# A change to a kernel

A Trainium2 kernel in raw Bass for eight cores. Each change is traced through the code before it is run; then its result is given, and at the end why.

## The kernel

This version passes the check below. Parts that the changes do not touch are left out, as marked.

~~~python
import math
import contextlib
import numpy as np
import ml_dtypes
import concourse.bass as bass
import concourse.mybir as mybir
from concourse.bass_utils import run_bass_kernel_spmd
F32 = mybir.dt.float32
BF16 = mybir.dt.bfloat16
U8 = mybir.dt.uint8
Alu = mybir.AluOpType
Act = mybir.ActivationFunctionType
AX = mybir.AxisListType.X
BF = ml_dtypes.bfloat16
DM, NST, NH, IF, T = 1024, 16, 16, 2816, 2048
NT = T // 128
HF = T // 2
RIEMANN = (14.134725142, 21.022039639, 25.01085758, 30.424876126, 32.935061588,
           37.586178159, 40.918719012, 43.327073281, 48.005150881, 49.773832478,
           52.970321478, 56.446247697, 59.347044003, 60.831778525, 65.112544048,
           67.079810529, 69.546401711, 72.067157674, 75.704690699, 77.144840069,
           79.33737502, 82.910380854, 84.735492981, 87.425274613, 88.809111208,
           92.491899271, 94.651344041, 95.870634228, 98.831194218, 101.317851006,
           103.72553804, 105.446623052)
TWO_PI = 2.0 * math.pi
TURN_HI = 6.28125
TURN_LO = TWO_PI - TURN_HI
TO_WHOLE = 1.5 * 2.0 ** 23
PI_LOW = 3.1415925
CONST_VALS = [1e-5, -0.5, math.pi / 2, -1.0, 1.0, 2.0, 0.0, 1e-30]
def host_constants():
# ... lines 32 to 46 left out
    c["iv_col"] = np.ascontiguousarray(np.tile(inv_freq, 4)[:, None])
# ... lines 48 to 53 left out
def qk_perm():
    perm = np.arange(3072)
    for sec in range(2):
        for h in range(NH):
            base = sec * 1024 + h * 64
            perm[base:base + 64] = base + np.concatenate([np.arange(0, 64, 2), np.arange(1, 64, 2)])
    return perm
# ... lines 61 to 88 left out
INPUT_SPECS = [
# ... lines 90 to 98 left out
DRAM_SPECS = [
    ("c_scr", (16, T), BF16), ("x2_scr", (T, DM), F32), ("xq_scr", (T, DM), BF16),
    ("cos_scr", (NH, 2, 32, T), BF16), ("sin_scr", (NH, 2, 32, T), BF16),
    ("wg_scr", (IF, DM), BF16), ("wu_scr", (IF, DM), BF16), ("wd_scr", (DM, IF), BF16),
    ("hq_scr", (T, IF), BF16),
]
K = 1024
SBUF_MAP = [
# ... lines 107 to 121 left out
    ("cosb", 128, 2 * T, BF16, 177 * K), ("sinb", 128, 2 * T, BF16, 185 * K), ("nsinb", 128, 2 * T, BF16, 193 * K),
    ("diag0", 128, 16 * HF, BF16, 44 * K), ("xp_s", 128, 2 * HF, F32, 76 * K), ("diag1", 128, 16 * HF, BF16, 100 * K),
    ("C_b", 128, 16 * HF, BF16, 132 * K), ("h_s", 128, 3 * HF, F32, 164 * K), ("dA_s", 128, 3 * HF, BF16, 176 * K),
    ("hc_s", 128, 5 * HF, BF16, 182 * K), ("u_b", 128, HF, BF16, 192 * K), ("uT_s", 128, 2 * HF, BF16, 194 * K),
# ... lines 126 to 141 left out
ARENA = 207 * K + 512
WPIECES = ([("w_gate", nt, 0, 1024) for nt in range(22)] + [("w_up", nt, 0, 1024) for nt in range(22)]
           + [("w_down", nt, o, min(1024, IF - o)) for nt in range(8) for o in (0, 1024, 2048)])
WSCR = {"w_gate": "wg_scr", "w_up": "wu_scr", "w_down": "wd_scr"}
NSLICES = [(i * 512, 512) for i in range(5)] + [(2560, 256)]
CALLS = [("xn", i, 0, DM) for i in range(NT)] + WPIECES
NQ = len(CALLS)
QH, KD = NQ, 24
class Prog:
    def __init__(self, nc, es):
        self.nc, self.es, self.sems = nc, es, {}
        self.d = {}
        for nm, sh, dt in INPUT_SPECS:
            self.d[nm] = nc.dram_tensor(nm, list(sh), dt, kind="ExternalInput").ap()
        self.d["out"] = nc.dram_tensor("out", [T, DM], F32, kind="ExternalOutput").ap()
        for nm, sh, dt in DRAM_SPECS:
            self.d[nm] = nc.dram_tensor(nm, list(sh), dt, kind="Internal").ap()
        base = nc.sbuf_base + (-nc.sbuf_base) % 32
        es.enter_context(nc.sbuf_tensor("arena", [128, ARENA], U8))
        self.t = {nm: nc.alloc_sbuf_tensor_at(nm, [p, w], dt, offset=base + off) for nm, p, w, dt, off in SBUF_MAP}
        self.ps = es.enter_context(nc.psum_tensor("ps", [128, 4096], F32))
        self.fences = {}
    def bank(self, i, n=1):
        return self.ps[:, i * 512:(i + n) * 512]
    def sem(self, name):
        if name not in self.sems:
            self.sems[name] = self.es.enter_context(self.nc.semaphore(name))
        return self.sems[name]
    def fence(self, e, who):
        k = self.fences[who] = self.fences.get(who, 0) + 1
        e.drain().then_inc(self.sem("stage_done"), 1)
        e.wait_ge(self.sem("stage_done"), 5 * k)
def slot(tile, i, w):
    return tile[:, i * w:(i + 1) * w]
CONST_ACT = [("cvals", "c_cv"), ("ls_col", "c_ls"), ("iv_col", "c_iv"), ("ident_bf16", "c_identb"), ("a_log", "w_acol")]
CONST_SP = [("ident_f32", "c_identf"), ("mneg", "c_mneg"), ("ones2", "c_ones2"), ("ones128", "c_ones128"),
            ("ones_row", "c_ones"), ("d_col", "w_dcol"), ("b_dt_col", "w_bdt")]
N_ACT, N_SP = 16 * len(CONST_ACT), 16 * len(CONST_SP)
def const_scalar(P, act):
    t = P.t
    for nm, tile in CONST_ACT:
        act.dma_start(out=t[tile][:], in_=P.d[nm]).then_inc(P.sem("const_in"), 16)
    act.dma_start(out=t["posb"][:], in_=P.d["pos"].broadcast_to([128, T])).then_inc(P.sem("pos_in"), 16)
    act.wait_ge(P.sem("const_in"), N_ACT)
    act.activation(t["rp_sc"][:, 0:4], t["c_ls"][:], Act.Exp).then_inc(P.sem("rp_scale"), 1)
    act.activation(t["w_acol"][:], t["w_acol"][:], Act.Exp).then_inc(P.sem("a_exp"), 1)
def const_sync(P, sp):
    for nm, tile in CONST_SP:
        sp.dma_start(out=P.t[tile][:], in_=P.d[nm]).then_inc(P.sem("const_sp"), 16)
def const_gpsimd(P, pool):
    t = P.t
    pool.dma_start(out=t["w_xpb"][:].rearrange("p (c m) -> p c m", c=8),
                   in_=P.d["w_xproj"].rearrange("(c p) m -> p c m", p=128)).then_inc(P.sem("const_cast"), 16)
    pool.dma_start(out=t["w_dtt"][:], in_=P.d["w_dt_t"]).then_inc(P.sem("const_cast"), 16)
    pool.dma_start(out=t["bias_b"][:], in_=P.d["bias_ri"]).then_inc(P.sem("const_cast"), 16)
    pool.wait_ge(P.sem("core_in"), 32)
def angle_vector(P, dve, q):
    t = P.t
    th, kt = t["th"][:], t["kt"][:]
    r, a = t["red"][:, 0:T], t["red"][:, T:2 * T]
    if q == 0:
        dve.wait_ge(P.sem("const_in"), N_ACT)
        dve.wait_ge(P.sem("pos_in"), 16)
        dve.wait_ge(P.sem("rp_scale"), 1)
    dve.tensor_scalar(th, t["posb"][:], t["c_iv"][:, 0:1], t["rp_sc"][:, q:q + 1], Alu.mult, Alu.mult)
    dve.drain()
    dve.tensor_scalar(kt, th, 1.0 / TWO_PI, TO_WHOLE, Alu.mult, Alu.add)
    dve.drain()
    dve.tensor_scalar(kt, kt, TO_WHOLE, None, Alu.subtract)
    dve.drain()
    dve.scalar_tensor_tensor(th, kt, -TURN_HI, th, Alu.mult, Alu.add)
    dve.drain()
    if q >= 1:
        dve.wait_ge(P.sem("tab_done"), 3 * q)
    dve.scalar_tensor_tensor(r, kt, -TURN_LO, th, Alu.mult, Alu.add)
    dve.drain()
    dve.tensor_scalar(r, r, PI_LOW, -PI_LOW, Alu.min, Alu.max)
    dve.drain()
    dve.scalar_tensor_tensor(a, r, -1.0, r, Alu.mult, Alu.max).then_inc(P.sem("angle_done"), 1)
def tables_scalar(P, act, q):
    t = P.t
    r, a = t["red"][:, 0:T], t["red"][:, T:2 * T]
    act.wait_ge(P.sem("angle_done"), q + 1)
    if q >= 2:
        act.wait_ge(P.sem(f"tab_out{q % 2}"), 256 * (q // 2))
    act.activation(slot(t["cosb"], q % 2, T), a, Act.Sin, bias=math.pi / 2, scale=-1.0).then_inc(P.sem("tab_done"), 1)
    act.activation(slot(t["sinb"], q % 2, T), r, Act.Sin).then_inc(P.sem("tab_done"), 1)
    act.activation(slot(t["nsinb"], q % 2, T), r, Act.Sin, scale=-1.0).then_inc(P.sem("tab_done"), 1)
def tables_sync(P, sp, q):
    s = q % 2
    for i, (scr, tile, halves) in enumerate((("cos_scr", "cosb", (0, 1)), ("sin_scr", "sinb", (1,)),
                                             ("sin_scr", "nsinb", (0,)))):
        sp.wait_ge(P.sem("tab_done"), 3 * q + i + 1)
        for b in halves:
            for h in range(4):
                sp.dma_start(out=P.d[scr][4 * q + h, b],
                             in_=slot(P.t[tile], s, T)[32 * h:32 * h + 32, :]).then_inc(P.sem(f"tab_out{s}"), 16)
def tt_matrix(P, e, i, acc, tmp, done):
    g1, g2 = P.t["g1"], P.t["g2"]
    def outer(out, c):
        a = g1[:, i * 512 + c * 128:i * 512 + (c + 1) * 128].rearrange("p (b o) -> p b o", o=1)
        b = g2[:, i * 64 + c * 16:i * 64 + (c + 1) * 16].rearrange("p (o e) -> p o e", o=1)
        e.tensor_tensor(P.t[out][:].rearrange("p (b e) -> p b e", e=16), a.broadcast_to([128, 128, 16]),
                        b.broadcast_to([128, 128, 16]), Alu.mult)
    outer(acc, 0)
    for c in range(1, 4):
        e.drain()
        outer(tmp, c)
        e.drain()
        last = e.tensor_tensor(P.t[acc][:], P.t[acc][:], P.t[tmp][:], Alu.add)
    last.then_inc(P.sem(done), 1)
def tt_scalar(P, act):
    act.wait_ge(P.sem("mr_done"), 1)
    act.copy(P.t["wr_m"][:], P.t["mr_acc"][:])
    act.wait_ge(P.sem("mi_done"), 1)
    act.copy(P.t["wi_m"][:], P.t["mi_acc"][:])
    act.activation(P.t["wn_m"][:], P.t["mi_acc"][:], Act.Copy, scale=-1.0)
def stats_tile(P, dve, src, i):
    b6 = P.t["bn6"][:, (i % 2) * 12:(i % 2) * 12 + 12]
    dve.bn_stats(b6[:, 0:6], src[:, 0:512])
    dve.bn_stats(b6[:, 6:12], src[:, 512:1024])
    dve.drain()
    return dve.bn_aggr(P.t["mv"][:, 2 * i:2 * i + 2], b6)
def rstd_scalar(P, act, g, var_sem, done_sem):
    act.wait_ge(P.sem(var_sem), g + 1)
    act.activation(P.t["lnv"][:, 4 * g:4 * g + 4], P.t["mv"][:, 8 * g + 1:8 * g + 8:2], Act.Ln, bias=1e-5)
    act.drain()
    act.activation(P.t["rstd"][:, 4 * g:4 * g + 4], P.t["lnv"][:, 4 * g:4 * g + 4], Act.Exp,
                   scale=-0.5).then_inc(P.sem(done_sem), 1)
def lna_sync(P, sp):
    for i in range(NT):
        if i >= 8:
            sp.wait_ge(P.sem("lna_normed"), i - 7)
        sp.dma_start(out=slot(P.t["xa"], i % 8, DM),
                     in_=P.d["x"][i * 128:(i + 1) * 128, :]).then_inc(P.sem(f"xa_in{i % 8}"), 16)
        if i == 1:
            sp.dma_start(out=P.t["g1"][:], in_=P.d["g1rep"]).then_inc(P.sem("core_in"), 16)
            sp.dma_start(out=P.t["g2"][:], in_=P.d["g2rep"]).then_inc(P.sem("core_in"), 16)
        if i == 7:
            const_sync(P, sp)
    for g in range(4):
        tables_sync(P, sp, g)
        sp.wait_ge(P.sem("xp_evicted"), g + 1)
        sp.dma_start(out=P.d["c_scr"][:, g * 512:(g + 1) * 512],
                     in_=P.t["xpb"][80:96, g * 512:(g + 1) * 512]).then_inc(P.sem("bc_out"), 16)
    for s in range(2):
        sp.wait_ge(P.sem(f"tab_out{s}"), 512)
    sp.wait_ge(P.sem("const_sp"), N_SP)
def lna_vector(P, dve):
    for g in range(4):
        for i in range(4 * g, 4 * g + 4):
            dve.wait_ge(P.sem(f"xa_in{i % 8}"), 16 * (i // 8 + 1))
            last = stats_tile(P, dve, slot(P.t["xa"], i % 8, DM), i)
            if i % 4 == 3:
                last.then_inc(P.sem("lna_var"), 1)
            else:
                dve.drain()
        dve.wait_ge(P.sem("lna_rstd"), g + 1)
        for i in range(4 * g, 4 * g + 4):
            if i >= 4:
                dve.wait_ge(P.sem("lna_turned"), i - 3)
            dve.tensor_scalar(slot(P.t["xnb"], i % 4, DM), slot(P.t["xa"], i % 8, DM), P.t["mv"][:, 2 * i:2 * i + 1],
                              P.t["rstd"][:, i:i + 1], Alu.subtract, Alu.mult).then_inc(P.sem("lna_normed"), 1)
        angle_vector(P, dve, g)
    dve.wait_ge(P.sem("a_exp"), 1)
    dve.tensor_scalar(P.t["w_acol"][:], P.t["w_acol"][:], -1.0, None, Alu.mult)
def turn_tile(pe, bank, src, ident):
    for k in range(8):
        mm = pe.transpose(bank.bitcast(BF16)[:, k * 128:(k + 1) * 128], src[:, k * 128:(k + 1) * 128], ident)
    return mm
def lna_tensor(P, pe):
    t = P.t
    pe.wait_ge(P.sem("const_in"), N_ACT)
    pe.wait_ge(P.sem("const_cast"), 48)
    for i in range(NT):
        pe.wait_ge(P.sem("lna_normed"), i + 1)
        if i >= 2:
            pe.wait_ge(P.sem("lna_evicted"), i - 1)
        turn_tile(pe, P.bank(i % 2), slot(t["xnb"], i % 4, DM), t["c_identb"][:]).then_inc(P.sem("lna_turned"), 1)
        if i % 4 == 3:
            g = i // 4
            pe.wait_ge(P.sem("lna_evicted"), i + 1)
            if g >= 2:
                pe.wait_ge(P.sem("xp_evicted"), g - 1)
            for dc in range(8):
                mm = pe.matmul(P.bank(2 + g % 2)[0:96, :], t["w_xpb"][:, dc * 96:(dc + 1) * 96],
                               t["xnT"][:, dc * T + g * 512:dc * T + (g + 1) * 512], start=(dc == 0), stop=(dc == 7))
            mm.then_inc(P.sem("xp_mm"), 1)
            for tt in range(4 * g, 4 * g + 4):
                for dc in range(8):
                    mm = pe.matmul(P.bank(4)[:, tt * 16:(tt + 1) * 16],
                                   t["xnT"][:, dc * T + tt * 128:dc * T + (tt + 1) * 128],
                                   t["w_xpb"][:, dc * 96 + 64:dc * 96 + 80], start=(dc == 0), stop=(dc == 7))
            mm.then_inc(P.sem("btok_mm"), 1)
def lna_scalar(P, act):
    t = P.t
    for g in range(4):
        rstd_scalar(P, act, g, "lna_var", "lna_rstd")
        for i in range(4 * g, 4 * g + 4):
            act.wait_ge(P.sem("lna_turned"), i + 1)
            act.copy(t["xnT"][:].rearrange("p (c m) -> p c m", c=8)[:, :, i * 128:(i + 1) * 128],
                     P.bank(i % 2).bitcast(BF16).rearrange("p (c m) -> p c m", c=8)).then_inc(P.sem("lna_evicted"), 1)
        act.wait_ge(P.sem("xp_mm"), g + 1)
        act.copy(t["xpb"][:, g * 512:(g + 1) * 512], P.bank(2 + g % 2)[0:96, :]).then_inc(P.sem("xp_evicted"), 1)
        tables_scalar(P, act, g)
def btok_scalar(P, act):
    act.wait_ge(P.sem("btok_mm"), 4)
    act.copy(P.t["btok"][:], P.bank(4)[:, 0:256]).then_inc(P.sem("btok_done"), 1)
def diag_gpsimd(P, pool):
    pool.wait_ge(P.sem("btok_done"), 1)
    pool.wait_ge(P.sem("lna_normed"), NT)
    ident = P.t["c_identb"][:].rearrange("p (o c) -> p o c", o=1).broadcast_to([128, 16, 128])
    for j in range(8):
        b = P.t["btok"][:, j * 16:(j + 1) * 16].rearrange("p (n o) -> p n o", o=1).broadcast_to([128, 16, 128])
        pool.tensor_tensor(P.t["diag0"][:].rearrange("p (n j c) -> p n j c", n=16, j=8)[:, :, j, :], ident, b, Alu.mult)
def diag_tile(P, act, hf, i):
    n, j = i // 8, i % 8
    col = (8 * hf + j) * 16 + n
    return act.activation(P.t[f"diag{hf}"][:, i * 128:(i + 1) * 128], P.t["c_identb"][:], Act.Copy,
                          scale=P.t["btok"][:, col:col + 1])
def scan_sync(P, sp):
    for n in range(16):
        c_load(P, sp, 0, n)
    for u in range(8):
        x2_piece(P, sp, u)
    for n in range(16):
        c_load(P, sp, 1, n)
        if n == 7:
            x2_piece(P, sp, 8)
    for u in range(9, 16):
        x2_piece(P, sp, u)
        if u == 13:
            sp.wait_ge(P.sem("sc_dBx"), 128)
            for i in range(8):
                xc_load(P, sp, i)
    for u in range(14, 16):
        x2_store(P, sp, u)
    sp.wait_ge(P.sem("x2_out"), 16 * 16)
def c_load(P, sp, hf, n):
    if hf == 1:
        sp.wait_ge(P.sem("sc_hc"), 16 * 7 + n + 1)
    sp.dma_start(out=slot(P.t["C_b"], n, HF), in_=P.d["c_scr"][n:n + 1, hf * HF:(hf + 1) * HF].broadcast_to([128, HF])
                 ).then_inc(P.sem(f"bc_in{n}"), 16)
def x2_piece(P, sp, u):
    if u >= 2:
        x2_store(P, sp, u - 2)
        sp.wait_ge(P.sem("x2_out"), 16 * (u - 1))
    hf, dc = u // 8, u % 8
    sp.dma_start(out=slot(P.t["xp_s"], u % 2, HF).rearrange("p (j m) -> p j m", j=8),
                 in_=P.d["x"][hf * HF:(hf + 1) * HF, dc * 128:(dc + 1) * 128].rearrange("(j p) m -> p j m", p=128)
                 ).then_inc(P.sem(f"xp_in{u % 2}"), 16)
def xc_load(P, sp, i):
    sp.dma_start(out=slot(P.t["xc"], i % 8, DM),
                 in_=P.d["x2_scr"][i * 128:(i + 1) * 128, :]).then_inc(P.sem(f"xc_in{i % 8}"), 16)
def x2_store(P, sp, u):
    hf, dc = u // 8, u % 8
    sp.wait_ge(P.sem("sc_x2"), u + 1)
    sp.dma_start(out=P.d["x2_scr"][hf * HF:(hf + 1) * HF, dc * 128:(dc + 1) * 128].rearrange("(j p) m -> p j m", p=128),
                 in_=slot(P.t["xp_s"], u % 2, HF).rearrange("p (j m) -> p j m", j=8)).then_inc(P.sem("x2_out"), 16)
def scan_dt(P, pe, u):
    hf, dc = u // 8, u % 8
    if u >= 2:
        pe.wait_ge(P.sem("sc_x2"), u - 1)
    if u >= 1:
        pe.wait_ge(P.sem("sc_uT"), u)
    for k in range(2):
        mm = pe.matmul(P.bank(6 + k), P.t["w_dtt"][:, dc * 128:(dc + 1) * 128],
                       P.t["xpb"][0:64, hf * HF + k * 512:hf * HF + (k + 1) * 512], start=True, stop=True)
    mm.then_inc(P.sem("dt_mm"), 1)
def scan_uT(P, pe, u):
    pe.wait_ge(P.sem("sc_u"), u + 1)
    pe.wait_ge(P.sem("dt_pre"), u + 1)
    turn_tile(pe, P.bank(6), P.t["u_b"][:], P.t["c_identb"][:]).then_inc(P.sem("sc_uT_mm"), 1)
def scan_turn(P, pe, u):
    pe.wait_ge(P.sem("sc_z"), u + 1)
    pe.wait_ge(P.sem("sc_uT"), min(u + 2, 16))
    for j in range(8):
        mm = pe.transpose(P.ps[:, 6 * 512 + j * 128:6 * 512 + (j + 1) * 128], P.t["dz_s"][:, j * 128:(j + 1) * 128],
                          P.t["c_identf"][:])
    mm.then_inc(P.sem("sc_zt"), 1)
def scan_dbx(P, pe, s):
    u, n = s // 16, s % 16
    if n == 0:
        pe.wait_ge(P.sem("sc_uT"), u + 1)
        if u == 8:
            pe.wait_ge(P.sem("diag1_done"), 128)
    if s >= 2:
        pe.wait_ge(P.sem("sc_scan"), s - 1)
    for j in range(8):
        at = (s % 2) * HF + j * 128
        mm = pe.matmul(P.ps[:, at:at + 128], slot(P.t["uT_s"], u % 2, HF)[:, j * 128:(j + 1) * 128],
                       P.t[f"diag{u // 8}"][:, (n * 8 + j) * 128:(n * 8 + j + 1) * 128], start=True, stop=True)
    mm.then_inc(P.sem("sc_dBx"), 1)
def scan_sum(P, pe, s):
    pe.wait_ge(P.sem("sc_hc"), s + 1)
    for k in range(2):
        mm = pe.matmul(P.bank(4 + k), P.t["c_identb"][:], slot(P.t["hc_s"], s % 5, HF)[:, k * 512:(k + 1) * 512],
                       start=False, stop=(s % 16 == 15))
    mm.then_inc(P.sem("sc_sum"), 1)
def scan_bias(P, pe, u):
    dc = u % 8
    if u >= 1:
        pe.wait_ge(P.sem("sc_z"), u)
    for k in range(2):
        pe.matmul(P.bank(4 + k), P.t["bias_b"][:, dc * 128:(dc + 1) * 128], P.t["c_ones"][:], start=True, stop=False)
def scan_tt(P, pe, u, ic):
    hf, dc = u // 8, u % 8
    if ic < 4:
        m, col = ("wr_m", dc * 128) if dc < 4 else ("wi_m", (dc - 4) * 128)
    else:
        m, col = ("wn_m", dc * 128) if dc < 4 else ("wr_m", (dc - 4) * 128)
    for k in range(2):
        pe.matmul(P.bank(4 + k), P.t[m][:, (ic % 4) * 512 + col:(ic % 4) * 512 + col + 128],
                  P.t["xnT"][:, ic * T + hf * HF + k * 512:ic * T + hf * HF + (k + 1) * 512], start=False, stop=False)
def scan_tensor(P, pe):
    scan_dt(P, pe, 0)
    scan_uT(P, pe, 0)
    scan_dbx(P, pe, 0)
    scan_dbx(P, pe, 1)
    for s in range(256):
        u, n = s // 16, s % 16
        if s + 2 < 256:
            scan_dbx(P, pe, s + 2)
        if n == 3:
            if u >= 1:
                scan_turn(P, pe, u - 1)
            scan_bias(P, pe, u)
            scan_sum(P, pe, s - 3)
        if n == 6 and u < 15:
            scan_dt(P, pe, u + 1)
        if n == 12 and u < 15:
            scan_uT(P, pe, u + 1)
        if 4 <= n < 12:
            scan_tt(P, pe, u, n - 4)
        if n != 2 and s >= 2:
            scan_sum(P, pe, s - 2)
    scan_sum(P, pe, 254)
    scan_sum(P, pe, 255)
    scan_turn(P, pe, 15)
def scan_pre(P, act, u):
    dc = u % 8
    if u == 0:
        act.wait_ge(P.sem("b88_in"), 1)
    act.wait_ge(P.sem("dt_mm"), u + 1)
    if u >= 2:
        act.wait_ge(P.sem("sc_zt"), u - 1)
    act.activation(P.t["dz_s"][:], P.bank(6, 2), Act.Relu, bias=P.t["w_b88"][:, dc:dc + 1],
                   scale=-1.0).then_inc(P.sem("dt_pre"), 1)
    act.drain()
def scan_delta(P, act, u):
    act.activation(P.t["dz_s"][:], P.t["dz_s"][:], Act.Exp, bias=P.t["w_b88"][:, 8:9], scale=-1.0)
    act.drain()
    if u >= 2:
        act.wait_ge(P.sem("sc_u"), u - 1)
    act.activation(slot(P.t["delta_b"], u % 2, HF), P.t["dz_s"][:], Act.Ln, bias=1.0).then_inc(P.sem("dt_delta"), 1)
def scan_uT_evict(P, act, u):
    act.wait_ge(P.sem("sc_uT_mm"), u + 1)
    if u >= 2:
        act.wait_ge(P.sem("sc_dBx"), 16 * (u - 1))
    act.copy(slot(P.t["uT_s"], u % 2, HF), P.bank(6).bitcast(BF16)).then_inc(P.sem("sc_uT"), 1)
def scan_scalar(P, act):
    t = P.t
    scan_pre(P, act, 0)
    scan_delta(P, act, 0)
    scan_uT_evict(P, act, 0)
    for s in range(256):
        u, n = s // 16, s % 16
        dc = u % 8
        if n == 10 and u < 15:
            scan_pre(P, act, u + 1)
        if n == 12 and u < 15:
            scan_delta(P, act, u + 1)
        if n == 15 and u < 15:
            scan_uT_evict(P, act, u + 1)
        if n == 0:
            act.wait_ge(P.sem("dt_delta"), u + 1)
        if s >= 3:
            act.wait_ge(P.sem("sc_scan"), s - 2)
        act.activation(slot(t["dA_s"], s % 3, HF), slot(t["delta_b"], u % 2, HF), Act.Exp,
                       scale=t["w_acol"][:, dc * 16 + n:dc * 16 + n + 1]).then_inc(P.sem("sc_dA"), 1)
        if 2 <= s < 130:
            scan_carry(P, act, s - 2)
        if s < 128:
            diag_tile(P, act, 1, s).then_inc(P.sem("diag1_done"), 1)
def scan_carry(P, act, s):
    act.wait_ge(P.sem("sc_scan"), s + 1)
    act.copy(P.t["carry"][:, s:s + 1], P.t["h_s"][:, (s % 3) * HF + HF - 1:(s % 3) * HF + HF]
             ).then_inc(P.sem("sc_carry"), 1)
def scan_u(P, dve, u):
    hf, dc = u // 8, u % 8
    dve.wait_ge(P.sem("dt_delta"), u + 1)
    if u >= 1:
        dve.wait_ge(P.sem("sc_uT_mm"), u)
    dve.tensor_tensor(P.t["u_b"][:], slot(P.t["delta_b"], u % 2, HF),
                      P.t["xnT"][:, dc * T + hf * HF:dc * T + (hf + 1) * HF], Alu.mult).then_inc(P.sem("sc_u"), 1)
def scan_z(P, dve, u):
    hf, dc = u // 8, u % 8
    dve.wait_ge(P.sem("sc_sum"), 16 * (u + 1))
    dve.wait_ge(P.sem("dt_delta"), min(u + 2, 16))
    dve.scalar_tensor_tensor(P.t["dz_s"][:], P.t["xnT"][:, dc * T + hf * HF:dc * T + (hf + 1) * HF],
                             P.t["w_dcol"][:, dc:dc + 1], P.bank(4, 2), Alu.mult, Alu.add).then_inc(P.sem("sc_z"), 1)
def scan_x2(P, dve, u):
    dve.wait_ge(P.sem("sc_zt"), u + 1)
    dve.wait_ge(P.sem(f"xp_in{u % 2}"), 16 * (u // 2 + 1))
    xp = slot(P.t["xp_s"], u % 2, HF)
    dve.tensor_tensor(xp, xp, P.bank(6, 2), Alu.add).then_inc(P.sem("sc_x2"), 1)
def scan_vector(P, dve):
    t = P.t
    dve.memset(t["w_b88"][:, 8:9], 88.0)
    dve.tensor_scalar(t["w_b88"][:, 0:8], t["w_bdt"][:], -1.0, 88.0, Alu.mult, Alu.add).then_inc(P.sem("b88_in"), 1)
    scan_u(P, dve, 0)
    for s in range(256):
        u, n = s // 16, s % 16
        dc = u % 8
        if n == 3 and u >= 1:
            scan_z(P, dve, u - 1)
        if n == 6 and u >= 1:
            scan_x2(P, dve, u - 1)
        if n == 12 and u < 15:
            scan_u(P, dve, u + 1)
        dve.wait_ge(P.sem("sc_dBx"), s + 1)
        dve.wait_ge(P.sem("sc_dA"), s + 1)
        if s >= 3:
            dve.wait_ge(P.sem("sc_hc"), s - 2)
            dve.wait_ge(P.sem("sc_carry"), min(s - 2, 128))
        if u == 8:
            dve.wait_ge(P.sem("sc_carry"), 128)
        dve.tensor_tensor_scan(slot(t["h_s"], s % 3, HF), slot(t["dA_s"], s % 3, HF), P.bank(2 * (s % 2), 2),
                               0.0 if u < 8 else t["carry"][:, dc * 16 + n:dc * 16 + n + 1],
                               Alu.mult, Alu.add).then_inc(P.sem("sc_scan"), 1)
    scan_z(P, dve, 15)
    scan_x2(P, dve, 15)
def scan_gpsimd(P, pool):
    for s in range(256):
        u, n = s // 16, s % 16
        pool.wait_ge(P.sem(f"bc_in{n}"), 16 * (u // 8 + 1))
        pool.wait_ge(P.sem("sc_scan"), s + 1)
        if s >= 5:
            pool.wait_ge(P.sem("sc_sum"), s - 4)
        pool.tensor_tensor(slot(P.t["hc_s"], s % 5, HF), slot(P.t["h_s"], s % 3, HF), slot(P.t["C_b"], n, HF),
                           Alu.mult).then_inc(P.sem("sc_hc"), 1)
F_A = 1.1 * 2.0 ** 22
F_S = math.sqrt(0.185) * 2.0 ** 11
def blocks(ap, w):
    return ap.rearrange("p (b k) -> p b k", k=16)
def per_block(P, name, k, w):
    nb = w // 16
    return P.t[name][:, (k % 3) * 64:(k % 3) * 64 + nb]
def q_head(P, dve, k, src, w):
    am, rs, ns = (per_block(P, nm, k, w) for nm in ("q_am", "q_rs", "q_ns"))
    if k >= 3:
        dve.wait_ge(P.sem("q_done"), k - 2)
    dve.tensor_reduce(am.rearrange("p (b o) -> p b o", o=1), blocks(src, w), AX, Alu.max, apply_absolute_value=True)
    dve.drain()
    dve.tensor_scalar(ns, am, -1.0 / 6.0, -1e-12, Alu.mult, Alu.min)
    dve.tensor_scalar(am, am, (1.0 + 2.0 ** -22) / 6.0, 1e-12, Alu.mult, Alu.max)
    dve.drain()
    dve.reciprocal(rs, am).then_inc(P.sem("q_scale"), 1)
def q_norm(P, pool, k, src, w):
    rs = per_block(P, "q_rs", k, w).rearrange("p (b o) -> p b o", o=1).broadcast_to([128, w // 16, 16])
    pool.wait_ge(P.sem("q_scale"), k + 1)
    if k >= 3:
        pool.wait_ge(P.sem("q_rounded"), k - 2)
    pool.tensor_tensor(blocks(slot(P.t["q_v"], k % 3, 1024)[:, 0:w], w), blocks(src, w), rs,
                       Alu.mult).then_inc(P.sem("q_v"), 1)
def q_square(P, act, k, w, sq, slots):
    act.wait_ge(P.sem("q_v"), k + 1)
    if k >= slots:
        act.wait_ge(P.sem("q_rounded"), k - slots + 1)
    act.activation(sq[:, 0:w], slot(P.t["q_v"], k % 3, 1024)[:, 0:w], Act.Square, scale=F_S).then_inc(P.sem("q_sq"), 1)
def q_round(P, dve, k, w, sq):
    v, sq = slot(P.t["q_v"], k % 3, 1024)[:, 0:w], sq[:, 0:w]
    dve.wait_ge(P.sem("q_sq"), k + 1)
    dve.scalar_tensor_tensor(v, sq, F_A, v, Alu.add, Alu.add)
    dve.drain()
    if k >= 2:
        dve.wait_ge(P.sem("q_done"), k - 1)
    dve.scalar_tensor_tensor(slot(P.t["q_r"], k % 2, 1024)[:, 0:w], sq, F_A, v,
                             Alu.add, Alu.subtract).then_inc(P.sem("q_rounded"), 1)
def sq_q(P, k):
    return slot(P.t["q_sq"], k % 2, 1024)
def sq_h(P, k):
    return P.bank(6, 2)
def q_scale_back(P, pool, k, w):
    ns = per_block(P, "q_ns", k, w).rearrange("p (b o) -> p b o", o=1).broadcast_to([128, w // 16, 16])
    pool.wait_ge(P.sem("q_rounded"), k + 1)
    if k >= 3:
        pool.wait_ge(P.sem(f"q_out{k % 3}"), 16 * (k // 3))
    pool.tensor_tensor(blocks(slot(P.t["q_w"], k % 3, 1024)[:, 0:w], w),
                       blocks(slot(P.t["q_r"], k % 2, 1024)[:, 0:w], w), ns, Alu.mult).then_inc(P.sem("q_done"), 1)
def outs(i, n):
    return len(range(i, n, 3))
def call_v(P, k):
    return slot(P.t["q_v"], k % 3, 1024)[:, 0:CALLS[k][3]]
def call_load(P, sp, k):
    src, i, o, w = CALLS[k]
    if k >= 3:
        sp.wait_ge(P.sem("q_rounded"), k - 2)
    rows = P.d["x2_scr" if src == "xn" else src][i * 128:(i + 1) * 128, o:o + w]
    sp.dma_start(out=call_v(P, k), in_=rows).then_inc(P.sem(f"q_in{k % 3}"), 16)
def call_store(P, sp, k):
    src, i, o, w = CALLS[k]
    sp.wait_ge(P.sem("q_done"), k + 1)
    sp.dma_start(out=P.d["xq_scr" if src == "xn" else WSCR[src]][i * 128:(i + 1) * 128, o:o + w],
                 in_=slot(P.t["q_w"], k % 3, 1024)[:, 0:w]).then_inc(P.sem(f"q_out{k % 3}"), 16)
def step_sync(P, sp, p):
    if p + 1 < NQ:
        call_load(P, sp, p + 1)
    if 3 <= p < NQ + 3:
        call_store(P, sp, p - 3)
def xn_scalar(P, act, k):
    act.wait_ge(P.sem(f"q_in{k % 3}"), 16 * (k // 3 + 1))
    act.activation(call_v(P, k), call_v(P, k), Act.Identity, bias=P.t["nmr"][:, k:k + 1],
                   scale=P.t["rstd"][:, k:k + 1]).then_inc(P.sem("q_xn"), 1)
def step_vector(P, dve, p):
    if p < NQ:
        if p < NT:
            dve.wait_ge(P.sem("q_xn"), p + 1)
        else:
            dve.wait_ge(P.sem(f"q_in{p % 3}"), 16 * (p // 3 + 1))
        q_head(P, dve, p, call_v(P, p), CALLS[p][3])
    if 1 <= p < NQ + 1:
        q_round(P, dve, p - 1, CALLS[p - 1][3], sq_q(P, p - 1))
def step_gpsimd(P, pool, p):
    if p < NQ:
        q_norm(P, pool, p, call_v(P, p), CALLS[p][3])
    if 1 <= p < NQ + 1:
        q_scale_back(P, pool, p - 1, CALLS[p - 1][3])
def step_scalar(P, act, p):
    if 1 <= p < NQ + 1:
        q_square(P, act, p - 1, CALLS[p - 1][3], sq_q(P, p - 1), 2)
    if p + 1 < NT:
        xn_scalar(P, act, p + 1)
def lnc_sync(P, sp):
    for i in range(8, NT):
        sp.wait_ge(P.sem("lnc_normed"), i - 7)
        xc_load(P, sp, i)
    call_load(P, sp, 0)
def lnc_vector(P, dve):
    for g in range(4):
        for i in range(4 * g, 4 * g + 4):
            dve.wait_ge(P.sem(f"xc_in{i % 8}"), 16 * (i // 8 + 1))
            last = stats_tile(P, dve, slot(P.t["xc"], i % 8, DM), i)
            if i % 4 == 3:
                last.then_inc(P.sem("lnc_var"), 1)
            else:
                dve.drain()
        dve.wait_ge(P.sem("lnc_rstd"), g + 1)
        dve.scalar_tensor_tensor(P.t["nmr"][:, 4 * g:4 * g + 4], P.t["mv"][:, 8 * g:8 * g + 8:2], -1.0,
                                 P.t["rstd"][:, 4 * g:4 * g + 4], Alu.mult, Alu.mult)
        for i in range(4 * g, 4 * g + 4):
            if i >= 4:
                dve.wait_ge(P.sem("lnc_turned"), i - 3)
            dve.tensor_scalar(slot(P.t["xn2b"], i % 4, DM), slot(P.t["xc"], i % 8, DM), P.t["mv"][:, 2 * i:2 * i + 1],
                              P.t["rstd"][:, i:i + 1], Alu.subtract, Alu.mult).then_inc(P.sem("lnc_normed"), 1)
def lnc_scalar(P, act):
    for g in range(4):
        rstd_scalar(P, act, g, "lnc_var", "lnc_rstd")
        for i in range(4 * g, 4 * g + 4):
            act.wait_ge(P.sem("lnc_turned"), i + 1)
            act.copy(P.t["xn2T"][:].rearrange("p (c m) -> p c m", c=8)[:, :, i * 128:(i + 1) * 128],
                     P.bank(i % 2).bitcast(BF16).rearrange("p (c m) -> p c m", c=8)).then_inc(P.sem("lnc_evicted"), 1)
def lnc_tensor(P, pe):
    for i in range(NT):
        pe.wait_ge(P.sem("lnc_normed"), i + 1)
        if i >= 2:
            pe.wait_ge(P.sem("lnc_evicted"), i - 1)
        turn_tile(pe, P.bank(i % 2), slot(P.t["xn2b"], i % 4, DM), P.t["c_identb"][:]).then_inc(P.sem("lnc_turned"), 1)
def lnc_gpsimd(P, pool):
    for dc in range(2):
        wqk_load(P, pool, dc, (0, 1))
    wv_load(P, pool, 0)
def qkv_steps(m):
    return range((m * KD + 47) // 48, ((m + 1) * KD + 47) // 48)
def wqk_load(P, pool, dc, qks):
    for qk in qks:
        if dc >= 2:
            pool.wait_ge(P.sem("qk_mm"), 4 * (dc - 2) + 2 * qk + 2)
        pool.dma_start(out=slot(P.t["wqk"], 2 * (dc % 2) + qk, 1024).rearrange("p (c m) -> p c m", c=8),
                       in_=P.d["w_qkv"][:, qk * 1024 + dc * 128:qk * 1024 + (dc + 1) * 128]
                       .rearrange("(c p) m -> p c m", p=128)).then_inc(P.sem(f"wqk_in{dc % 2}"), 16)
def wv_load(P, pool, vh):
    pool.dma_start(out=P.t[f"wv{vh}"][:].rearrange("p (c m) -> p c m", c=8),
                   in_=P.d["w_qkv"][:, 2048 + vh * 512:2048 + (vh + 1) * 512].rearrange("(c p) m -> p c m", p=128)
                   ).then_inc(P.sem("wv_in"), 16)
def qkv_gpsimd(P, pool):
    for m in range(48):
        if m % 4 == 2 and m // 4 + 2 < 8:
            wqk_load(P, pool, m // 4 + 2, (0,))
        if m % 4 == 0 and 2 <= m // 4 + 1 < 8:
            wqk_load(P, pool, m // 4 + 1, (1,))
        for p in qkv_steps(m):
            step_gpsimd(P, pool, p)
        if m == 32:
            pool.wait_ge(P.sem("qk_mm"), 32)
            wv_load(P, pool, 1)
    pool.wait_ge(P.sem("wv_in"), 32)
def qk_unit(P, pe, m):
    t = P.t
    dc, qk, hf = m // 4, m // 2 % 2, m % 2
    pe.wait_ge(P.sem(f"wqk_in{dc % 2}"), 16 * (2 * (dc // 2) + 2))
    if m >= 3:
        pe.wait_ge(P.sem("qk_evicted"), m - 2)
    for kc in range(8):
        for j in range(2):
            mm = pe.matmul(P.bank(2 * (m % 3) + j), slot(t["wqk"], 2 * (dc % 2) + qk, 1024)[:, kc * 128:(kc + 1) * 128],
                           t["xn2T"][:, kc * T + hf * HF + j * 512:kc * T + hf * HF + (j + 1) * 512],
                           start=(kc == 0), stop=(kc == 7))
    mm.then_inc(P.sem("qk_mm"), 1)
def qk_norms(P, pe, w):
    dc, qk, hf = w // 4, w // 2 % 2, w % 2
    pe.wait_ge(P.sem("qk_squared"), w + 1)
    for tt in range(8):
        col = qk * 256 + (hf * 8 + tt) * 16 + 2 * dc
        mm = pe.matmul(P.ps[:, 6 * 512 + col:6 * 512 + col + 2], slot(P.t["sq_s"], w % 2, HF)[:, tt * 128:(tt + 1) * 128],
                       P.t["c_ones2"][:], start=True, stop=True)
    mm.then_inc(P.sem("qk_norm"), 1)
def v_unit(P, pe, vu):
    t = P.t
    vh, kp = vu // 8, vu % 8
    b = 2 * ((32 + vu) % 3)
    pe.wait_ge(P.sem("wv_in"), 16 * (vh + 1))
    pe.wait_ge(P.sem("qk_evicted"), min(30 + vu, 32))
    if vu >= 3:
        pe.wait_ge(P.sem("v_evicted"), vu - 2)
    for kt in range(2):
        for kc in range(8):
# ... lines 769 to 790 left out
def qk_square(P, act, w):
    dc, qk, hf = w // 4, w // 2 % 2, w % 2
    act.wait_ge(P.sem("rot_done"), w + 1)
    if w >= 2:
        act.wait_ge(P.sem("qk_norm"), w - 1)
    act.activation(slot(P.t["sq_s"], w % 2, HF), P.t["kT" if qk else "qT"][:, dc * T + hf * HF:dc * T + (hf + 1) * HF],
                   Act.Square).then_inc(P.sem("qk_squared"), 1)
def qkv_scalar(P, act):
    t = P.t
    xn_scalar(P, act, 0)
    for m in range(48):
        if m < 32:
            act.wait_ge(P.sem("qk_mm"), m + 1)
            if m >= 2:
                act.wait_ge(P.sem("rot_done"), m - 1)
            act.copy(slot(t["raw"], m % 2, HF), P.bank(2 * (m % 3), 2)).then_inc(P.sem("qk_evicted"), 1)
        else:
            vh, kp = (m - 32) // 8, m % 8
            act.wait_ge(P.sem("v_mm"), m - 31)
            act.copy(t["v_s"][:].rearrange("p (k h m) -> p k h m", k=16, h=16)[:, 2 * kp:2 * kp + 2, 8 * vh:8 * vh + 8, :],
                     P.bank(2 * (m % 3), 2).rearrange("p (k h m) -> p k h m", k=2, h=8)).then_inc(P.sem("v_evicted"), 1)
        if 3 <= m < 35:
# ... lines 813 to 821 left out
def qk_rotate(P, dve, m):
    t = P.t
    dc, qk, hf = m // 4, m // 2 % 2, m % 2
    raw, sw = slot(t["raw"], m % 2, HF), slot(t["swp"], m % 2, HF)
    dve.wait_ge(P.sem("qk_evicted"), m + 1)
    dve.wait_ge(P.sem(f"rot_tab{hf}"), 32 * (m // 4 + 1))
    dve.wait_ge(P.sem(f"rot_swapped{m % 2}"), 64 * (m // 2 + 1))
    dve.tensor_tensor(raw, raw, slot(t["cos_t"], hf, HF), Alu.mult)
    dve.tensor_tensor(sw, sw, slot(t["sin_t"], hf, HF), Alu.mult)
    dve.drain()
    dve.tensor_tensor(t["kT" if qk else "qT"][:, dc * T + hf * HF:dc * T + (hf + 1) * HF], raw, sw,
                      Alu.add).then_inc(P.sem("rot_done"), 1)
def qkv_vector(P, dve):
    for m in range(48):
# ... lines 836 to 847 left out
def bound_norms(P, dve):
    nm = P.t["nm"]
    dve.wait_ge(P.sem("qk_norm"), 32)
    for qk in range(2):
        dve.tensor_reduce(nm[:, qk * 64:(qk + 1) * 64].rearrange("p (c h o) -> p c h o", c=4, o=1),
                          P.ps[:, 6 * 512 + qk * 256:6 * 512 + (qk + 1) * 256].rearrange("p (c l h) -> p c h l", c=4, l=4),
                          AX, Alu.max)
    for c in range(1, 4):
        dve.drain()
        now = nm[:, 64 + c * 16:80 + c * 16]
        last = dve.tensor_tensor(now, now, nm[:, 48 + c * 16:64 + c * 16], Alu.max)
    last.then_inc(P.sem("bound_in"), 1)
def bound_product(P, dve):
    mh = P.t["mh"]
    dve.wait_ge(P.sem("bound_turned"), 1)
    dve.tensor_reduce(mh[:, 0:2].rearrange("p (a o) -> p a o", o=1),
                      P.ps[0:64, 6 * 512:6 * 512 + 256].rearrange("p (a m) -> p a m", a=2), AX, Alu.max)
    dve.drain()
    dve.tensor_tensor(mh[:, 2:3], mh[:, 0:1], mh[:, 1:2], Alu.mult).then_inc(P.sem("bound_prod"), 1)
def bound_diagonal(P, dve):
    t = P.t
    mh = t["mh"]
    dve.wait_ge(P.sem("bound_root"), 1)
    dve.tensor_scalar(mh[:, 5:6], mh[:, 4:5], -0.125, None, Alu.mult)
    dve.drain()
    dve.tensor_scalar(t["dneg"][:], t["c_identb"][0:64, 0:64], mh[:, 5:6], None, Alu.mult).then_inc(P.sem("bound_diag"), 1)
def table_load(P, sp, m):
    dc, hf = m // 4, m % 2
    for tile, scr in (("cos_t", "cos_scr"), ("sin_t", "sin_scr")):
        sp.dma_start(out=slot(P.t[tile], hf, HF),
                     in_=P.d[scr][2 * dc:2 * dc + 2].rearrange("h b i t -> (h b i) t")[:, hf * HF:(hf + 1) * HF]
                     ).then_inc(P.sem(f"rot_tab{hf}"), 16)
# ... lines 880 to 896 left out
def unit0(g):
    c, dc = g // 8, g % 8
    return 16 * c * (c + 1) + dc * 4 * (c + 1)
def steps_upto(g):
    c = g // 8
    return KD + ((NQ - KD) * (4 * c * (c + 1) + (g % 8 + 1) * (c + 1)) + 79) // 80
def att_steps(g):
    return range(steps_upto(g - 1) if g else KD, steps_upto(g) if g < 31 else NQ + 3)
def att_units(g):
    return [(unit0(g) + kt, kt) for kt in range(4 * (g // 8 + 1))]
def first_query(c, kt):
    return 128 * max(0, kt - 4 * c)
def att_score(P, pe, g, V, kt):
    t = P.t
    c, dc = g // 8, g % 8
# ... lines 912 to 924 left out
def att_av(P, pe, g, V, kt):
    t = P.t
    c, dc = g // 8, g % 8
    pe.wait_ge(P.sem("at_exp"), 2 * V + 2)
    if kt == 0 and g >= 2:
        pe.wait_ge(P.sem("at_taken"), g - 1)
    if kt == 0 and dc == 0:
        pe.wait_ge(P.sem("at_inverted" if c else "at_consts"), max(c, 1))
    lo = first_query(c, kt)
# ... lines 934 to 937 left out
    for hh in range(2):
        mm = pe.matmul(P.bank(6)[64 * hh:64 * hh + 64, lo:512], t["c_comb"][:, 7 - dc:71 - dc],
                       slot(t["prob"], (2 * V + hh) % 8, 512)[:, lo:512],
                       start=(dc == 0 and kt == 0), stop=(dc == 7 and kt == 4 * c + 3))
    mm.then_inc(P.sem("at_av"), 1)
def spread_bank(P, g):
    return P.bank(7 if g < 24 else g % 4)
def att_spread(P, pe, g):
    dc = g % 8
    pe.wait_ge(P.sem("at_inverted"), g // 8 + 1)
    if g >= 1:
        pe.wait_ge(P.sem("at_norm"), g if g <= 24 else max(24, g - 3))
    for hh in range(2):
        r = slice(64 * hh, 64 * hh + 8)
        mm = pe.matmul(spread_bank(P, g)[64 * hh:64 * hh + 64, :], P.t["c_pick"][r, dc * 64:dc * 64 + 64], P.t["rcp_s"][r, :],
                       start=True, stop=True)
    mm.then_inc(P.sem("at_spread"), 1)
def att_tensor(P, pe):
    units = [(g, u) for g in range(32) for u in att_units(g)]
    for V in range(len(units) + 2):
# ... lines 958 to 960 left out
        if V >= 2:
            g, (_, kt) = units[V - 2]
            att_av(P, pe, g, V - 2, kt)
            if g >= 8 and kt == 2 * (g // 8 + 1):
                att_spread(P, pe, g - 8)
    for g in range(24, 32):
        att_spread(P, pe, g)
def att_places():
    at = {}
    for g in range(32):
        steps, n = att_steps(g), 4 * (g // 8 + 1)
        for k, p in enumerate(steps):
            at.setdefault(unit0(g) + k * n // len(steps), []).append(p)
    return at
def att_take(P, act, g):
    act.wait_ge(P.sem("at_av"), unit0(g) + 4 * (g // 8 + 1))
    if g >= 8:
        act.wait_ge(P.sem("at_norm"), g - 7)
    act.copy(slot(P.t["av_s"], g % 8, 512), P.bank(4 + g % 2)).then_inc(P.sem("at_taken"), 1)
def att_scalar(P, act):
    at = att_places()
    for g in range(32):
        c = g // 8
        for V, kt in att_units(g):
# ... lines 985 to 988 left out
            for hh in range(2):
                h = 2 * (g % 8) + hh
                act.activation(slot(P.t["prob"], (2 * V + hh) % 8, 512)[:, lo:512], P.bank(2 * (V % 2) + hh)[:, lo:512],
                               Act.Exp, bias=P.t["shf_s"][:, c * 16 + h:c * 16 + h + 1],
                               scale=0.125).then_inc(P.sem("at_exp"), 1)
            if kt == 1 and g >= 1:
                att_take(P, act, g - 1)
            for p in at.get(V, ()):
                step_scalar(P, act, p)
    att_take(P, act, 31)
def att_gpsimd(P, pool):
    for p in range(KD, NQ + 1):
        step_gpsimd(P, pool, p)
def att_consts(P, dve):
    t = P.t
    dve.memset(t["c_comb"][:], 0.0)
    for hh in range(2):
        r = slice(64 * hh, 64 * hh + 8)
        dve.tensor_copy(t["c_pick"][r, :].rearrange("p (d m) -> p d m", d=8),
                        t["c_identf"][r, r].rearrange("p (d o) -> p d o", o=1).broadcast_to([8, 8, 64]))
    dve.drain()
    dve.memset(t["c_comb"][:].rearrange("p (a b) -> p a b", b=8)[:, :, 7:8], 1.0).then_inc(P.sem("at_consts"), 1)
def att_invert(P, dve, c):
    dve.wait_ge(P.sem("at_av"), unit0(8 * c + 7) + 4 * (c + 1))
    if c >= 1:
        dve.wait_ge(P.sem("at_spread"), 8 * c)
    dve.reciprocal(P.t["rcp_s"][:], P.bank(6)).then_inc(P.sem("at_inverted"), 1)
def att_norm(P, dve, g):
    c, dc = g // 8, g % 8
    dve.wait_ge(P.sem("at_taken"), g + 1)
    dve.wait_ge(P.sem("at_spread"), g + 1)
    dve.tensor_tensor(P.t["avT"][:, dc * T + c * 512:dc * T + (c + 1) * 512], slot(P.t["av_s"], g % 8, 512),
                      spread_bank(P, g), Alu.mult).then_inc(P.sem("at_norm"), 1)
def att_vector(P, dve):
    att_consts(P, dve)
    for g in range(32):
        for p in att_steps(g):
            step_vector(P, dve, p)
        if g >= 8:
            att_norm(P, dve, g - 8)
        if g % 8 == 7:
            att_invert(P, dve, g // 8)
    for g in range(24, 32):
        att_norm(P, dve, g)
def att_sync(P, sp):
    for p in range(KD, NQ + 3):
        step_sync(P, sp, p)
    for i in range(3):
        sp.wait_ge(P.sem(f"q_out{i}"), 16 * outs(i, NQ))
NU = 48
def hw(k):
    return 2 * NSLICES[k // 8][1]
def slice_load(P, sp, s):
    o, w = NSLICES[s]
    if s >= 2:
        sp.wait_ge(P.sem("gu_mm"), 16 * (s - 1))
    for tile, scr in (("wg_b", "wg_scr"), ("wu_b", "wu_scr")):
        sp.dma_start_transpose(out=slot(P.t[tile], s % 2, 4096).rearrange("p (kc m) -> p kc m", kc=8)[:, :, 0:w],
                               in_=P.d[scr][o:o + w, :]).then_inc(P.sem(f"gu_in{s % 2}"), 16)
def hq_store(P, sp, k):
    o, w = NSLICES[k // 8]
    sp.wait_ge(P.sem("q_done"), QH + k + 1)
    sp.dma_start(out=P.d["hq_scr"][256 * (k % 8):256 * (k % 8) + 256, o:o + w].rearrange("(j p) f -> p j f", j=2),
                 in_=slot(P.t["q_w"], (QH + k) % 3, 1024)[:, 0:2 * w].rearrange("p (j f) -> p j f", j=2)
                 ).then_inc(P.sem(f"q_out{(QH + k) % 3}"), 16)
def gu_sync(P, sp):
    slice_load(P, sp, 0)
    for g in range(4):
        sp.dma_start_transpose(out=P.t["xqT"][:].rearrange("p (c t) -> p c t", c=8)[:, :, g * 512:(g + 1) * 512],
                               in_=P.d["xq_scr"][g * 512:(g + 1) * 512, :]).then_inc(P.sem(f"xq_in{g}"), 16)
    slice_load(P, sp, 1)
    for i in range(2):
        sp.dma_start_transpose(out=slot(P.t["wd_b"], i, 11264).rearrange("p (f m) -> p f m", f=11),
                               in_=P.d["wd_scr"][:, 1408 * i:1408 * i + 1408]).then_inc(P.sem("wd_in"), 16)
    for k in range(NU):
        hq_store(P, sp, k)
        if k % 8 == 7 and k // 8 + 2 < 6:
            slice_load(P, sp, k // 8 + 2)
    for i in range(3):
# ... lines 1068 to 1116 left out
def gu_gpsimd(P, pool):
    for k in range(NU + 1):
        if k < NU:
            q_norm(P, pool, QH + k, slot(P.t["hh_s"], k % 3, 1024)[:, 0:hw(k)], hw(k))
        if k >= 1:
            q_scale_back(P, pool, QH + k - 1, hw(k - 1))
def down_sync(P, sp):
    for tt in range(NT):
        if tt >= 3:
            sp.wait_ge(P.sem(f"out_done{tt % 3}"), 16 * (tt // 3))
        sp.dma_start_transpose(out=slot(P.t["hq_t"], tt % 3, 2816).rearrange("p (f m) -> p f m", f=22),
                               in_=P.d["hq_scr"][tt * 128:(tt + 1) * 128, :]).then_inc(P.sem(f"hq_in{tt % 3}"), 16)
        sp.dma_start(out=slot(P.t["x2_t"], tt % 3, DM),
                     in_=P.d["x2_scr"][tt * 128:(tt + 1) * 128, :]).then_inc(P.sem(f"x2_in{tt % 3}"), 16)
        if tt >= 2:
            out_store(P, sp, tt - 2)
# ... lines 1133 to 1136 left out
def out_store(P, sp, tt):
    sp.wait_ge(P.sem("dn_added"), 2 * tt + 2)
    sp.dma_start(out=P.d["out"][tt * 128:(tt + 1) * 128, :],
                 in_=slot(P.t["x2_t"], tt % 3, DM)).then_inc(P.sem(f"out_done{tt % 3}"), 16)
def down_gpsimd(P, pool):
    pool.dma_start(out=P.t["wo_b"][:].rearrange("p (c m) -> p c m", c=8),
                   in_=P.d["w_o"].rearrange("(c p) m -> p c m", p=128)).then_inc(P.sem("wo_in"), 16)
    pool.wait_ge(P.sem("wo_in"), 16)
# ... lines 1145 to 1149 left out
        for hf in range(2):
# ... lines 1151 to 1161 left out
def down_vector(P, dve):
    for tt in range(NT):
        dve.wait_ge(P.sem(f"x2_in{tt % 3}"), 16 * (tt // 3 + 1))
        for hf in range(2):
            a = slot(P.t["x2_t"], tt % 3, DM)[:, hf * 512:(hf + 1) * 512]
            dve.wait_ge(P.sem("dn_mm"), 2 * tt + hf + 1)
            dve.tensor_tensor(a, a, P.bank(2 * (tt % 4) + hf), Alu.add).then_inc(P.sem("dn_added"), 1)
def sync_program(P, sp):
    lna_sync(P, sp)
# ... lines 1171 to 1245 left out
def build_program():
    nc = bass.Bass("TRN2", target_bir_lowering=False)
    es = contextlib.ExitStack()
    P = Prog(nc, es)
# ... lines 1250 to 1272 left out
~~~

## The check

Each version is built for the chip and then run in the instruction-level simulator with its race detector on. The run must end, and the outputs must be finite and agree with the reference within bounds. A version can fail by a data race, a semaphore race, a deadlock, NaN or inf, wrong values, a read of memory that it has not written, or a refusal by the build. The simulator fills memory that was never written with NaN and refuses most reads of bytes that still belong to an earlier tile. The race detector takes semaphore waits and drains, with what follows from them, as order. Queue order serves between TensorE's matmuls and transposes, except in the row-tile case below; on another engine it does not order a compute instruction's write after an earlier compute instruction's read, whatever the distance. It also counts as data races, when nothing orders them, two engines on one PSUM bank and 32-partition quadrant, reads included; two matmuls from different row tiles of one tiling mode into one bank and quadrant; and two Pool instructions in which different Q7 cores both read or both write the same 16 partitions, the cores being counted from each operand's start partition. A wait on an engine's compute instruction covers its earlier compute instructions. Most reads of SBUF or PSUM bytes last written under another tensor's name are refused, padding included.

## Change 1, to the kernel above

~~~diff
--- before.py
+++ after.py
@@ -362,42 +362,34 @@
 def scan_sync(P, sp):
     for n in range(16):
         c_load(P, sp, 0, n)
-    for u in range(8):
-        x2_piece(P, sp, u)
+    x2_copy(P, sp)
     for n in range(16):
         c_load(P, sp, 1, n)
-        if n == 7:
-            x2_piece(P, sp, 8)
-    for u in range(9, 16):
-        x2_piece(P, sp, u)
-        if u == 13:
-            sp.wait_ge(P.sem("sc_dBx"), 128)
-            for i in range(8):
-                xc_load(P, sp, i)
-    for u in range(14, 16):
-        x2_store(P, sp, u)
+    sp.wait_ge(P.sem("x2_out"), 16 * 8)
+    sp.wait_ge(P.sem("sc_dBx"), 16 * 13)
+    for i in range(8):
+        xc_load(P, sp, i)
     sp.wait_ge(P.sem("x2_out"), 16 * 16)
 def c_load(P, sp, hf, n):
     if hf == 1:
         sp.wait_ge(P.sem("sc_hc"), 16 * 7 + n + 1)
     sp.dma_start(out=slot(P.t["C_b"], n, HF), in_=P.d["c_scr"][n:n + 1, hf * HF:(hf + 1) * HF].broadcast_to([128, HF])
                  ).then_inc(P.sem(f"bc_in{n}"), 16)
-def x2_piece(P, sp, u):
-    if u >= 2:
-        x2_store(P, sp, u - 2)
-        sp.wait_ge(P.sem("x2_out"), 16 * (u - 1))
-    hf, dc = u // 8, u % 8
-    sp.dma_start(out=slot(P.t["xp_s"], u % 2, HF).rearrange("p (j m) -> p j m", j=8),
-                 in_=P.d["x"][hf * HF:(hf + 1) * HF, dc * 128:(dc + 1) * 128].rearrange("(j p) m -> p j m", p=128)
-                 ).then_inc(P.sem(f"xp_in{u % 2}"), 16)
 def xc_load(P, sp, i):
     sp.dma_start(out=slot(P.t["xc"], i % 8, DM),
                  in_=P.d["x2_scr"][i * 128:(i + 1) * 128, :]).then_inc(P.sem(f"xc_in{i % 8}"), 16)
-def x2_store(P, sp, u):
+def x2_copy(P, sp):
+    for i in range(4):
+        sp.dma_start(out=P.d["x2_scr"][i * 512:(i + 1) * 512, :],
+                     in_=P.d["x"][i * 512:(i + 1) * 512, :]).then_inc(P.sem("x2_base"), 16)
+def x2_store(P, pool, u):
     hf, dc = u // 8, u % 8
-    sp.wait_ge(P.sem("sc_x2"), u + 1)
-    sp.dma_start(out=P.d["x2_scr"][hf * HF:(hf + 1) * HF, dc * 128:(dc + 1) * 128].rearrange("(j p) m -> p j m", p=128),
-                 in_=slot(P.t["xp_s"], u % 2, HF).rearrange("p (j m) -> p j m", j=8)).then_inc(P.sem("x2_out"), 16)
+    pool.wait_ge(P.sem("sc_x2"), u + 1)
+    if u == 0:
+        pool.wait_ge(P.sem("x2_base"), 64)
+    pool.dma_start(out=P.d["x2_scr"][hf * HF:(hf + 1) * HF, dc * 128:(dc + 1) * 128].rearrange("(j p) m -> p j m", p=128),
+                   in_=slot(P.t["xp_s"], u % 2, HF).rearrange("p (j m) -> p j m", j=8),
+                   accum_op=Alu.add).then_inc(P.sem("x2_out"), 16)
 def scan_dt(P, pe, u):
     hf, dc = u // 8, u % 8
     if u >= 2:
@@ -507,6 +499,8 @@
     for s in range(256):
         u, n = s // 16, s % 16
         dc = u % 8
+        if n == 6 and u >= 1:
+            scan_x2(P, act, u - 1)
         if n == 10 and u < 15:
             scan_pre(P, act, u + 1)
         if n == 12 and u < 15:
@@ -523,6 +517,12 @@
             scan_carry(P, act, s - 2)
         if s < 128:
             diag_tile(P, act, 1, s).then_inc(P.sem("diag1_done"), 1)
+    scan_x2(P, act, 15)
+def scan_x2(P, act, u):
+    act.wait_ge(P.sem("sc_zt"), u + 1)
+    if u >= 2:
+        act.wait_ge(P.sem("x2_out"), 16 * (u - 1))
+    act.copy(slot(P.t["xp_s"], u % 2, HF), P.bank(6, 2)).then_inc(P.sem("sc_x2"), 1)
 def scan_carry(P, act, s):
     act.wait_ge(P.sem("sc_scan"), s + 1)
     act.copy(P.t["carry"][:, s:s + 1], P.t["h_s"][:, (s % 3) * HF + HF - 1:(s % 3) * HF + HF]
@@ -540,11 +540,6 @@
     dve.wait_ge(P.sem("dt_delta"), min(u + 2, 16))
     dve.scalar_tensor_tensor(P.t["dz_s"][:], P.t["xnT"][:, dc * T + hf * HF:dc * T + (hf + 1) * HF],
                              P.t["w_dcol"][:, dc:dc + 1], P.bank(4, 2), Alu.mult, Alu.add).then_inc(P.sem("sc_z"), 1)
-def scan_x2(P, dve, u):
-    dve.wait_ge(P.sem("sc_zt"), u + 1)
-    dve.wait_ge(P.sem(f"xp_in{u % 2}"), 16 * (u // 2 + 1))
-    xp = slot(P.t["xp_s"], u % 2, HF)
-    dve.tensor_tensor(xp, xp, P.bank(6, 2), Alu.add).then_inc(P.sem("sc_x2"), 1)
 def scan_vector(P, dve):
     t = P.t
     dve.memset(t["w_b88"][:, 8:9], 88.0)
@@ -555,8 +550,6 @@
         dc = u % 8
         if n == 3 and u >= 1:
             scan_z(P, dve, u - 1)
-        if n == 6 and u >= 1:
-            scan_x2(P, dve, u - 1)
         if n == 12 and u < 15:
             scan_u(P, dve, u + 1)
         dve.wait_ge(P.sem("sc_dBx"), s + 1)
@@ -570,7 +563,6 @@
                                0.0 if u < 8 else t["carry"][:, dc * 16 + n:dc * 16 + n + 1],
                                Alu.mult, Alu.add).then_inc(P.sem("sc_scan"), 1)
     scan_z(P, dve, 15)
-    scan_x2(P, dve, 15)
 def scan_gpsimd(P, pool):
     for s in range(256):
         u, n = s // 16, s % 16
@@ -580,6 +572,9 @@
             pool.wait_ge(P.sem("sc_sum"), s - 4)
         pool.tensor_tensor(slot(P.t["hc_s"], s % 5, HF), slot(P.t["h_s"], s % 3, HF), slot(P.t["C_b"], n, HF),
                            Alu.mult).then_inc(P.sem("sc_hc"), 1)
+        if n == 8 and u >= 1:
+            x2_store(P, pool, u - 1)
+    x2_store(P, pool, 15)
 F_A = 1.1 * 2.0 ** 22
 F_S = math.sqrt(0.185) * 2.0 ** 11
 def blocks(ap, w):
~~~

### Trace

1. The diff in order.
 - `scan_sync`: the `x2_piece` and `x2_store` calls go. `x2_copy` follows the first C loads. SP then waits `x2_out` 128 and `sc_dBx` 208, issues eight `xc_load`, and waits `x2_out` 256.
 - `x2_piece` is removed, and with it `xp_in0/1` and the SP wait on `x2_out`.
 - `x2_copy`: four DRAM-to-DRAM copies of 512 rows, `x` to `x2_scr`, on `x2_base`.
 - `x2_store` moves to the Pool queue with `accum_op=Alu.add`; it waits `sc_x2`, and for u = 0 also `x2_base` 64.
 - `scan_x2` moves from VectorE to ScalarE as a copy of banks 6 and 7 into `xp_s`, with a new wait on `x2_out`.
 - `scan_gpsimd`: `x2_store(u-1)` after the product at n = 8, and `x2_store(15)` at the end.

2. Base copy. Four slices of 512 rows cover rows 0 to 2047 with no overlap. Each adds 16, and Pool waits for 64, the full total, so no partial count can pass it. Later stores follow that wait in Pool program order and need no second one. The accumulate therefore starts on landed data. The Trainium skill's DMA page ties accumulate to SWDGE; the new store is issued from Pool and its operands are float32 on both sides, so no cast arises either.

3. Do accumulates overlap one another? Store u covers rows hf*1024 to hf*1024+1023 and columns dc*128 to dc*128+127. The 16 pieces are disjoint, so no read-modify-write meets another on the same bytes. Each names every element once. The SBUF side keeps partitions in dim 0.

4. Deadlock. Take u = 1, s = 22 on ScalarE: `scan_x2(0)` waits `sc_zt` 1. That comes from `scan_turn(0)` in TensorE iteration 19, after `scan_dbx(21)`, which needs `sc_scan` 20.
 Scan 19 needs dA 19, issued in ScalarE iteration 19, and carry 17, from iteration 18. Both precede 22.
 `scan_z(0)`, ahead of scan 19 on VectorE, needs `sc_sum` 16. Sum 15 is issued in TensorE iteration 17. Its product needs no Pool wait beyond earlier work, because the new Pool wait comes only after product 24.
 Pool at s = 24 waits `sc_x2` 1, produced at ScalarE iteration 22, which depends on nothing past product 24.
 At the tail, `scan_x2(15)` needs `sc_zt` 16 and `x2_out` 224, then Pool issues store 15. No cycle appears.

5. Banks 6 and 7. TensorE overwrites them in `scan_dt(u+1)` at n = 6, after `pe.wait_ge(P.sem("sc_x2"), u)` with the program's u. That count is now the completion of the ScalarE copy, so the write follows the read. `scan_pre` on the same banks is also ScalarE and waits `dt_mm`, so it comes later. The move adds no second engine to those banks at this point, and VectorE reads only banks 0 to 5 in the scan.

6. Can ScalarE write `xp_s` safely? `xp_s` has two 4 KiB slots, and `scan_x2(u)` reuses the one of store u-2. Its guard is `act.wait_ge(P.sem("x2_out"), 16 * (u - 1))`. Before the change the store and wait were adjacent on SP:
 - `x2_store(P, sp, u - 2)` then wait 16*(u-1), with exactly u-1 stores issued. The wait meant that all had landed.
 Now the number of issued stores must be recounted. Take u = 2. `scan_x2(2)` stands in ScalarE iteration 54 and waits 16. Pool issues store 0 after product 24 and store 1 after product 40.
 By iteration 53 ScalarE has waited `sc_scan` 51. Scan 50 on VectorE waited `sc_hc` 48, so products through 47 were complete, and Pool had passed store 1 in its program. Both stores can be in flight, for a possible 32.

7. Does anything make store 0 land before store 1 starts? Pool waits `sc_x2` 2 before store 1. That is `scan_x2(1)`, which has no `x2_out` wait because u < 2. So store 1 is issued with store 0 unconfirmed. A value of 16 may come from store 0, from store 1, or from a mixture of their engines.
 The DMA page of the Trainium skill says that two DMAs in flight on one semaphore let the lower wait pass early, and that sharing a queue or engine is no completion order. Sharing the Pool queue therefore does not close the question.

8. A middle and a last trip. At u = 8 the wait is 112. Store 7 is issued after product 136, while `scan_x2(8)` is in iteration 150; store 6 is not required to have landed, since `scan_x2(7)` asked for only 96. Stores 6 and 7 both can contribute to 112. At u = 15 the wait is 224, with stores 13 and 14 both outstanding and 240 possible. The ambiguity holds in every trip from u = 2.

9. The consequence. If store u-1 supplies the 16, ScalarE overwrites slot u % 2 while store u-2 may still read it. That would also be an unordered SBUF access, but it is reached through the ambiguous wait.

10. The SP wait for 128 before `xc_load`. Store 8 follows product 152 and waits `sc_x2` 9. `scan_x2(8)` asks only for 112, so store 7 may still be in flight when store 8 is issued. Then 128 can be filled by store 8 before store 7 lands, and the loads of rows 0 to 1023 read columns of store 7. The wait on `sc_dBx` 208 does not repair it. The final 256 is the full sum and is sound.

11. Lifetime of the other moved reads. `xc` aliasing is in omitted map lines; the earlier code loaded it after `sc_dBx` 128, and 208 is later, so that release still holds. No line left waits on `xp_in`. The new copy's source and destination are both float32, a legal ScalarE PSUM read and SBUF write.

12. Weighing. The arithmetic stays x plus the mixer output, no cycle was found, and operands look legal. The fault is `x2_out`: waits 16*(u-1) and 128 can be met by either of two concurrent stores. It is structural and first arises at `scan_x2(2)`; the slot overwrite and stale read follow from it. The remaining doubt is whether the detector takes Pool-queue DMAs as completing in order. The forecast is a semaphore race.

Verdict before the run: it fails with a semaphore race (chance of passing: 17 in 100).

### Result

The version failed with a semaphore race.

~~~text
SemaphoreRace: Activation (I-16815) waits for semaphore $135 x2_out >= 16, which can be met by Pool (I-20115) (incremented it to 16) and also by Pool (I-20181) (incremented it to 32): on hardware the wait may pass after either.
~~~

## Trying a fix

Steps 6 and 7 found it: `scan_x2(2)` is the Activation wait for 16, and Pool stores 0 and 1, both in flight, are the increments to 16 and 32. Step 10's wait for 128 has the same fault. Each `xp_s` slot needs its own semaphore.

~~~diff
--- before.py
+++ after.py
@@ -366,9 +366,11 @@
     for n in range(16):
         c_load(P, sp, 1, n)
-    sp.wait_ge(P.sem("x2_out"), 16 * 8)
+    for i in range(2):
+        sp.wait_ge(P.sem(f"x2_out{i}"), 16 * 4)
     sp.wait_ge(P.sem("sc_dBx"), 16 * 13)
     for i in range(8):
         xc_load(P, sp, i)
-    sp.wait_ge(P.sem("x2_out"), 16 * 16)
+    for i in range(2):
+        sp.wait_ge(P.sem(f"x2_out{i}"), 16 * 8)
 def c_load(P, sp, hf, n):
     if hf == 1:
@@ -390,5 +392,5 @@
     pool.dma_start(out=P.d["x2_scr"][hf * HF:(hf + 1) * HF, dc * 128:(dc + 1) * 128].rearrange("(j p) m -> p j m", p=128),
                    in_=slot(P.t["xp_s"], u % 2, HF).rearrange("p (j m) -> p j m", j=8),
-                   accum_op=Alu.add).then_inc(P.sem("x2_out"), 16)
+                   accum_op=Alu.add).then_inc(P.sem(f"x2_out{u % 2}"), 16)
 def scan_dt(P, pe, u):
     hf, dc = u // 8, u % 8
@@ -522,5 +524,5 @@
     act.wait_ge(P.sem("sc_zt"), u + 1)
     if u >= 2:
-        act.wait_ge(P.sem("x2_out"), 16 * (u - 1))
+        act.wait_ge(P.sem(f"x2_out{u % 2}"), 16 * (u // 2))
     act.copy(slot(P.t["xp_s"], u % 2, HF), P.bank(6, 2)).then_inc(P.sem("sc_x2"), 1)
 def scan_carry(P, act, s):
~~~

Store u follows `scan_x2(u)`, which waits for every earlier store of its parity, so only one store per semaphore is in flight. SP's two waits for 64 cover stores 0 to 7; stores 8 and 9 are ordered after the increments counted. The final totals are 128 each. One semaphore is added, within the number that the removed `xp_in0` and `xp_in1` freed. An unseen fault in the accumulating stores or a left-out use of `x2_out` is the remaining risk. Chance of passing: 88 in 100.

The patched version passed the check.

The run confirms that the patched version passes; it was not run on a chip. The patch cures the fault, with all four changed sites tested together. Per-parity totals leave two stores free to be in flight, one per `xp_s` slot, so it gives up no part of the change and no overlap that the two slots allow. The printed lines show no other `x2_out` wait to mend; the forecast's remark on left-out lines names a risk and is no finding.

## Why change 1 failed

The deciding rule is the Trainium skill's DMA page: two DMAs in flight on one semaphore let the lower wait pass early, and one queue does not order completion.

Before the change, `x2_piece` followed each of stores 0 to 13 with an SP wait for its full total before the next store was issued. On a chip, the early pass could let ScalarE overwrite an `xp_s` slot that a store still reads; not run.

The trace in hindsight. The forecast of a semaphore race was right. Steps 6 and 7 decided it. Recounted and standing: iterations 54 and 150, products 24, 40, 136 and 152, and the waits 112, 128 and 224. Step 11 rests on left-out `SBUF_MAP` lines for `xc`.

The result settles step 12's doubt for this wait: the detector does not take the Pool queue as ordering the increments of stores 0 and 1. Step 10's second fault, SP's wait for 128, is absent from the patched version: store 8 follows `scan_x2(8)`, which waits for 64 on `x2_out0`, and store 9 follows `scan_x2(9)`, which waits for 64 on `x2_out1`.

To carry over. When DMA stores move to another queue and the wait that kept them one at a time goes away, find for each remaining wait the stores on that semaphore that it does not count. Each is safe if its increment is ordered after the wait, or after the increments that the wait counts. If neither holds, restore such an order, make the wait the full sum of the stores that can be in flight, or give each in-flight slot its own semaphore.
